# TensorE issue order in the FFN phases: gate-broadcast matmuls relative to the second-layer matmuls

A Trainium2 kernel in raw Bass, reviewed for correctness before it was run.

## The reference

~~~python
import numpy as np
import jax
import jax.numpy as jnp
def _softmax(x, axis=-1):
    return jax.nn.softmax(x, axis=axis)
def _gelu(x):
    return jax.nn.gelu(x, approximate=True)
def _silu(x):
    return jax.nn.silu(x)
def _sigmoid(x):
    return jax.nn.sigmoid(x)
def _layernorm(x, axis=-1, eps=1e-05):
    m = jnp.mean(x, axis=axis, keepdims=True)
    v = jnp.var(x, axis=axis, keepdims=True)
    return (x - m) / jnp.sqrt(v + eps)
def _scatter_add(tgt, idx, src, axis=0):
    return tgt.at[idx].add(src)
def _segment_sum(src, seg, n):
    return jax.ops.segment_sum(src, seg, n)
kernel_name = 'mk_macaron_d1_jaxref_r8_69a994'
def setup_inputs(seed: int=0):
    np.random.seed(seed)
    _w = jnp.asarray
    def _L0_attn_setup():
        import jax, jax.numpy as jnp
        import numpy as np
        EMBED_DIM = 128
        LAMBDA_INIT = 0.8
        EPS = 1e-05
        key = jax.random.key(seed)
        ks = jax.random.split(key, 8)
        D = EMBED_DIM
        x = jax.random.normal(ks[0], (4, 256, D), dtype=jnp.float32)
        s = 1.0 / np.sqrt(D)
        w_q12 = jax.random.uniform(ks[1], (D, 2 * D), jnp.float32, -s, s)
        w_k12 = jax.random.uniform(ks[2], (D, 2 * D), jnp.float32, -s, s)
        w_v = jax.random.uniform(ks[3], (D, D), jnp.float32, -s, s)
        lambda_q1 = 0.1 * jax.random.normal(ks[4], (D,), jnp.float32)
        lambda_k1 = 0.1 * jax.random.normal(ks[5], (D,), jnp.float32)
        lambda_q2 = 0.1 * jax.random.normal(ks[6], (D,), jnp.float32)
        lambda_k2 = 0.1 * jax.random.normal(ks[7], (D,), jnp.float32)
        return {'x': x, 'w_q12': w_q12, 'w_k12': w_k12, 'w_v': w_v, 'lambda_q1': lambda_q1, 'lambda_k1': lambda_k1, 'lambda_q2': lambda_q2, 'lambda_k2': lambda_k2}
    _L0_attn_in = _L0_attn_setup()
    def _L0_ffn_setup():
        import jax, jax.numpy as jnp
        import numpy as np
        DIM = 128
        INTER = 128
        E = 8
        TOPK = 2
        ROUTE_SCALE = 1.0
        SHARED_INTER = 256
        B, S = (4, 256)
        def _moe_forward(x, gate_w, gate_b, w1, b1, w3, b3, w2, b2, ws1, bs1, ws3, bs3, ws2, bs2):
            Bq, Sq, D = x.shape
            xt = x.reshape(-1, D)
            logits = (xt @ gate_w.T + gate_b).astype(jnp.float32)
            scores = jax.nn.softmax(logits, axis=-1)
            top_w, top_i = jax.lax.top_k(scores, TOPK)
            weights = (top_w * ROUTE_SCALE).astype(x.dtype)
            gate_dense = jnp.sum(jax.nn.one_hot(top_i, E, dtype=x.dtype) * weights[..., None], axis=1)
            def expert(w1e, b1e, w3e, b3e, w2e, b2e):
                h = jax.nn.silu(xt @ w1e.T + b1e) * (xt @ w3e.T + b3e)
                return h @ w2e.T + b2e
            outs = jax.vmap(expert)(w1, b1, w3, b3, w2, b2)
            y = jnp.einsum('etd,te->td', outs, gate_dense)
            z = jax.nn.silu(xt @ ws1.T + bs1) * (xt @ ws3.T + bs3) @ ws2.T + bs2
            return (y + z).reshape(Bq, Sq, D)
        key = jax.random.key(seed)
        ks = jax.random.split(key, 10)
        def w(k, shape, scale=0.02):
            return jax.random.normal(k, shape, jnp.float32) * scale
        return {'x': jax.random.normal(ks[0], (B, S, DIM), jnp.float32), 'gate_w': w(ks[1], (E, DIM)), 'gate_b': jnp.zeros((E,), jnp.float32), 'w1': w(ks[2], (E, INTER, DIM)), 'b1': jnp.zeros((E, INTER), jnp.float32), 'w3': w(ks[3], (E, INTER, DIM)), 'b3': jnp.zeros((E, INTER), jnp.float32), 'w2': w(ks[4], (E, DIM, INTER)), 'b2': jnp.zeros((E, DIM), jnp.float32), 'ws1': w(ks[5], (SHARED_INTER, DIM)), 'bs1': jnp.zeros((SHARED_INTER,), jnp.float32), 'ws3': w(ks[6], (SHARED_INTER, DIM)), 'bs3': jnp.zeros((SHARED_INTER,), jnp.float32), 'ws2': w(ks[7], (DIM, SHARED_INTER)), 'bs2': jnp.zeros((DIM,), jnp.float32)}
    _L0_ffn_in = _L0_ffn_setup()
    _d = {'L0_attn_x': _L0_attn_in['x'], 'L0_attn_w_q12': _L0_attn_in['w_q12'], 'L0_attn_w_k12': _L0_attn_in['w_k12'], 'L0_attn_w_v': _L0_attn_in['w_v'], 'L0_attn_lambda_q1': _L0_attn_in['lambda_q1'], 'L0_attn_lambda_k1': _L0_attn_in['lambda_k1'], 'L0_attn_lambda_q2': _L0_attn_in['lambda_q2'], 'L0_attn_lambda_k2': _L0_attn_in['lambda_k2'], 'L0_ffn_gate_w': _L0_ffn_in['gate_w'], 'L0_ffn_gate_b': _L0_ffn_in['gate_b'], 'L0_ffn_w1': _L0_ffn_in['w1'], 'L0_ffn_b1': _L0_ffn_in['b1'], 'L0_ffn_w3': _L0_ffn_in['w3'], 'L0_ffn_b3': _L0_ffn_in['b3'], 'L0_ffn_w2': _L0_ffn_in['w2'], 'L0_ffn_b2': _L0_ffn_in['b2'], 'L0_ffn_ws1': _L0_ffn_in['ws1'], 'L0_ffn_bs1': _L0_ffn_in['bs1'], 'L0_ffn_ws3': _L0_ffn_in['ws3'], 'L0_ffn_bs3': _L0_ffn_in['bs3'], 'L0_ffn_ws2': _L0_ffn_in['ws2'], 'L0_ffn_bs2': _L0_ffn_in['bs2']}
    _x0 = _d['L0_attn_x']
    _d['L0_attn_x'] = jax.random.normal(jax.random.fold_in(jax.random.key(seed), 1), (1, 2048, 128), dtype=_x0.dtype)
    del _x0
    return _d
def reference(L0_attn_x, L0_attn_w_q12, L0_attn_w_k12, L0_attn_w_v, L0_attn_lambda_q1, L0_attn_lambda_k1, L0_attn_lambda_q2, L0_attn_lambda_k2, L0_ffn_gate_w, L0_ffn_gate_b, L0_ffn_w1, L0_ffn_b1, L0_ffn_w3, L0_ffn_b3, L0_ffn_w2, L0_ffn_b2, L0_ffn_ws1, L0_ffn_bs1, L0_ffn_ws3, L0_ffn_bs3, L0_ffn_ws2, L0_ffn_bs2):
    def _L0_attn_ref(x, w_q12, w_k12, w_v, lambda_q1, lambda_k1, lambda_q2, lambda_k2):
        import jax, jax.numpy as jnp
        import numpy as np
        EMBED_DIM = 128
        LAMBDA_INIT = 0.8
        EPS = 1e-05
        D = x.shape[-1]
        scale = D ** (-0.25)
        q12 = jnp.einsum('bsd,de->bse', x, w_q12)
        k12 = jnp.einsum('bsd,de->bse', x, w_k12)
        q1, q2 = jnp.split(q12, 2, axis=-1)
        k1, k2 = jnp.split(k12, 2, axis=-1)
        v = jnp.einsum('bsd,de->bse', x, w_v)
        attn1 = jnp.einsum('bqd,bkd->bqk', q1, k1) * scale
        attn2 = jnp.einsum('bqd,bkd->bqk', q2, k2) * scale
        lam1 = jnp.exp(jnp.sum(lambda_q1 * lambda_k1))
        lam2 = jnp.exp(jnp.sum(lambda_q2 * lambda_k2))
        lam_full = lam1 - lam2 + LAMBDA_INIT
        diff = jax.nn.softmax(attn1, axis=-1) - lam_full * jax.nn.softmax(attn2, axis=-1)
        out = jnp.einsum('bqk,bkd->bqd', diff, v)
        rms = jnp.sqrt(jnp.mean(out * out, axis=-1, keepdims=True) + EPS)
        return out / rms * (1.0 - LAMBDA_INIT)
    def _L0_ffn_ref(x, gate_w, gate_b, w1, b1, w3, b3, w2, b2, ws1, bs1, ws3, bs3, ws2, bs2):
        import jax, jax.numpy as jnp
        import numpy as np
        DIM = 128
        INTER = 128
        E = 8
        TOPK = 2
        ROUTE_SCALE = 1.0
        SHARED_INTER = 256
        B, S = (4, 256)
        def _moe_forward(x, gate_w, gate_b, w1, b1, w3, b3, w2, b2, ws1, bs1, ws3, bs3, ws2, bs2):
            Bq, Sq, D = x.shape
            xt = x.reshape(-1, D)
            logits = (xt @ gate_w.T + gate_b).astype(jnp.float32)
            scores = jax.nn.softmax(logits, axis=-1)
            top_w, top_i = jax.lax.top_k(scores, TOPK)
            weights = (top_w * ROUTE_SCALE).astype(x.dtype)
            gate_dense = jnp.sum(jax.nn.one_hot(top_i, E, dtype=x.dtype) * weights[..., None], axis=1)
            def expert(w1e, b1e, w3e, b3e, w2e, b2e):
                h = jax.nn.silu(xt @ w1e.T + b1e) * (xt @ w3e.T + b3e)
                return h @ w2e.T + b2e
            outs = jax.vmap(expert)(w1, b1, w3, b3, w2, b2)
            y = jnp.einsum('etd,te->td', outs, gate_dense)
            z = jax.nn.silu(xt @ ws1.T + bs1) * (xt @ ws3.T + bs3) @ ws2.T + bs2
            return (y + z).reshape(Bq, Sq, D)
        return _moe_forward(x, gate_w, gate_b, w1, b1, w3, b3, w2, b2, ws1, bs1, ws3, bs3, ws2, bs2)
    x = L0_attn_x
    x = x + 0.5 * _L0_ffn_ref(_layernorm(x, axis=-1), L0_ffn_gate_w, L0_ffn_gate_b, L0_ffn_w1, L0_ffn_b1, L0_ffn_w3, L0_ffn_b3, L0_ffn_w2, L0_ffn_b2, L0_ffn_ws1, L0_ffn_bs1, L0_ffn_ws3, L0_ffn_bs3, L0_ffn_ws2, L0_ffn_bs2)
    x = x + _L0_attn_ref(_layernorm(x, axis=-1), L0_attn_w_q12, L0_attn_w_k12, L0_attn_w_v, L0_attn_lambda_q1, L0_attn_lambda_k1, L0_attn_lambda_q2, L0_attn_lambda_k2)
    x = x + 0.5 * _L0_ffn_ref(_layernorm(x, axis=-1), L0_ffn_gate_w, L0_ffn_gate_b, L0_ffn_w1, L0_ffn_b1, L0_ffn_w3, L0_ffn_b3, L0_ffn_w2, L0_ffn_b2, L0_ffn_ws1, L0_ffn_bs1, L0_ffn_ws3, L0_ffn_bs3, L0_ffn_ws2, L0_ffn_bs2)
    return x
_drawn_inputs = setup_inputs
def setup_inputs(seed=0):
    import zlib
    import numpy as np
    out = dict(_drawn_inputs(seed))
    spreads = {'L0_ffn_gate_b': (0.0, 0.577),
     'L0_ffn_b1': (0.0, 0.8),
     'L0_ffn_b3': (0.0, 0.8),
     'L0_ffn_b2': (0.0, 0.363),
     'L0_ffn_bs1': (0.0, 0.8),
     'L0_ffn_bs3': (0.0, 0.8),
     'L0_ffn_bs2': (0.0, 0.1)}
    factors = {'L0_attn_lambda_q1': 8.0,
     'L0_attn_lambda_q2': 6.757,
     'L0_attn_lambda_k2': 3.026,
     'L0_ffn_gate_w': 3.004,
     'L0_ffn_w1': 8.0,
     'L0_ffn_w3': 8.0,
     'L0_ffn_w2': 8.0,
     'L0_ffn_ws1': 6.398,
     'L0_ffn_ws3': 6.324,
     'L0_ffn_ws2': 5.778}
    for name, (base, spread) in spreads.items():
        noise = np.random.default_rng([zlib.crc32(name.encode()), seed]).standard_normal(out[name].shape)
        drawn = base * np.exp(spread * noise) if base else spread * noise
        out[name] = jnp.asarray(drawn.astype(out[name].dtype))
    for name, factor in factors.items():
        out[name] = (out[name] * factor).astype(out[name].dtype)
    return out
~~~

## The kernel before

This version passed the check below.

Parts that the change does not touch are left out, as marked.

~~~python
from contextlib import ExitStack
import concourse.bass as bass
from concourse import mybir
from concourse.alu_op_type import AluOpType as ALU
F32 = mybir.dt.float32
F32R = mybir.dt.float32r
ACT = mybir.ActivationFunctionType
AX_X = mybir.AxisListType.X
P = 128
TOP = 2
def macaron(nc, x_in, w_units, cols_in, gate_b, b2_rows, attn_w, lambdas, out):
    T, D = x_in.shape
    E = gate_b.shape[1]
    NT = T // P
    BT = 4
    BLK = BT * P
    NB = NT // BT
    NU = w_units.shape[1] // (3 * P)
    NSH = NU - E
    GT_ = 2
    GRP = GT_ * P
    NG = NT // GT_
    CH = BLK
    NCH = T // CH
    HALF = T // 2
    assert D == P and T == NB * BLK and NCH == 4 and NB * 2 == NG
    SCALE = float(D) ** -0.25
    EPS = 1e-5
    LAMBDA_INIT = 0.8
    LAG = 3
    HR = 4
    WR = 3
    WCH = 2
    NWC = NU // WCH
    ONE, LOW = 2 * E, 32
    GR = LOW + E + 1
    BHI, BLO = 2 * E + 1, E + 1
    with ExitStack() as ctx:
        def sb(name, shape, dt=F32):
            return ctx.enter_context(nc.sbuf_tensor(name, shape, dt))
        def sem(name):
            return ctx.enter_context(nc.semaphore(name))
        WORD = 4
        ARENA = (5 * 2 * BT * GRP + (2 * HR + WR + 1) * BLK + 3 * T) * WORD
# ... lines 45 to 48 left out
        xt_low = [sb(f"xt_low{i}", [P, T], F32R) for i in range(2)]
        w_high = sb("w_high", [P, NU, 3, P], F32R)
        w_low = sb("w_low", [P, NU, 3, P], F32R)
        v_high = sb("v_high", [P, NT, D], F32R)
        v_low = sb("v_low", [P, NT, D], F32R)
        gates_t = sb("gates_t", [P, T], F32R)
        gate_rows = sb("gate_rows", [P, (NT - 1) * GR + P])
        pick = sb("pick", [P, E, P], F32R)
        q_high = sb("q_high", [P, 2, 2 * GRP], F32R)
        q_low = sb("q_low", [P, 2, 2 * GRP], F32R)
# ... lines 59 to 63 left out
        ident = sb("ident", [P, P])
        cols = sb("cols", [P, 2 * NU + E])
        b1 = lambda u: cols[:, u:u + 1]
        b3 = lambda u: cols[:, NU + u:NU + u + 1]
        gb = sb("gb", [P, E])
        rank = sb("rank", [P, E])
        CONSTS = {"exponent": -0.5, "1/D": 1.0 / D, "EPS": EPS}
# ... lines 71 to 100 left out
        CHUNK = 2 * BT * GRP
        dt_parts, w = at("dt_parts", [P, 7, 2, BT, GRP], 0, F32R)
        assert w == 5 * CHUNK + 2 * HR * BLK
        h_ring, w = at("h_ring", [P, HR, 2, BLK], 5 * CHUNK, F32R)
        gated_ring, w = at("gated_ring", [P, WR, BLK], w)
        out_s, w = at("out_s", [P, BLK], w)
        p_rows, _ = at("p_rows", [P, 3, T], w)
        silu_ring, w = at("silu_ring", [P, 2, BLK], w)
        prod_ring, w = at("prod_ring", [P, 2, BLK], w)
        w_raw, w = at("w_raw", [P, NU, 3, P], 0)
        aw_raw, w = at("aw_raw", [P, 5, P], w)
        aw_high, w = at("aw_high", [P, 5, P], w, F32R)
# ... lines 113 to 123 left out
        slots = [ctx.enter_context(nc.psum_tensor(f"slot{i}", [P, 2 * BLK], F32)) for i in range(2)]
        bank = {i: ctx.enter_context(nc.psum_tensor(f"bank{i}", [P, BLK], F32)) for i in range(4, 8)}
        single = bank[7]
        ps_h1 = lambda u: slots[0][:, (u % 2) * BLK:(u % 2 + 1) * BLK]
        ps_h3 = lambda u: slots[1][:, (u % 2) * BLK:(u % 2 + 1) * BLK]
        out_bank = lambda b: 4 + b % 2
        gate_bank = lambda ph, b: 5 if (ph, b) == (2, 0) else 7
        FFN_TURN, SIDE_TURN = 6, 5
        dt_bank = lambda c: 4 + 2 * (c % 2)
        score_chunk = lambda c: slots[c // 2][:, (c % 2) * CH:(c % 2 + 1) * CH]
        OWN = 1
        SC = 2
        ORDER = 'ABs0123'
        DORDER = '0r1l23mcABe'
        LATE = ("q", "xt", "logits", "o", "gates")
# ... lines 139 to 147 left out
        out_stored = sem("out_stored")
        pool_const = sem("pool_const")
        w_high_done, w_low_done = sem("w_high_done"), sem("w_low_done")
        gw_high_done, gw_low_done = sem("gw_high_done"), sem("gw_low_done")
# ... lines 152 to 155 left out
        xt_high_done, xt_low_done = sem("xt_high_done"), sem("xt_low_done")
        z_ready, ez_done, gate_rows_ready, gates_t_done = (sem(n) for n in ("z_ready", "ez_done", "gate_rows_ready", "gates_t_done"))
        h1_full, h3_full, gb_full = sem("h1_full"), sem("h3_full"), sem("gb_full")
        silu_done, prod_done, gated_done = sem("silu_done"), sem("prod_done"), sem("gated_done")
        h_high_done, h_low_done, second_done = sem("h_high_done"), sem("h_low_done"), sem("second_done")
        out_full, out_s_done = sem("out_full"), sem("out_s_done")
# ... lines 162 to 168 left out
        dt_high_done, dt_low_done = sem("dt_high_done"), sem("dt_low_done")
        o_full, o_s_done, o_tok_done, ssq_done = (sem(n) for n in ("o_full", "o_s_done", "o_tok_done", "ssq_done"))
        factor_ready = sem("factor_ready")
        dve_chain, pool_chain, cleared = sem("dve_chain"), sem("pool_chain"), sem("cleared")
# ... lines 173 to 175 left out
        XT = (0, 1, 0)
        norm_no = lambda ph, b: ph * NB + b
        unit_no = lambda ph, u: (ph // 2) * NB * NU + u
        gated_no = lambda ph, u: (ph // 2) * NB * E + (u // NU) * E + max(u % NU - NSH, 0)
        BATCHES = [(0, 0, BT), (0, BT, BT), (0, 2 * BT, 2 * BT), (2, 0, 2 * BT), (2, 2 * BT, 2 * BT)]
        STAGES = 20
        logits_no = lambda ph, b: (ph // 2) * NB + b
        def released(kind, *at):
# ... lines 184 to 187 left out
            if kind == "gates":
                return gates_t_done, (at[0] // 2) * NB + at[1] + 1
            if kind == "out":
                return ffn_added, (at[0] // 2) * NB + at[1] + 1
# ... lines 192 to 198 left out
        def attention_side(t, f):
            if (t, f) == (0, 0):
                yield "v", NB - 1
            n = 2 * t + f
            if n % 4 == 0 and n // 4 + 1 < NG:
                yield "q", n // 4 + 1
            g, r = divmod(n - 10, 4)
            for kind, at in (("o", 0), ("add_a", 1), ("add_b", 2)):
                gg = g if r == at else -1
                if 0 <= gg < NG:
                    yield kind, gg
            b, r = divmod(n - 16, 8)
            for kind, at in (("norm_a", 0), ("norm_b", 1), ("xt", 3), ("logits", 5)):
                if r == at and 0 <= b < NB:
                    yield kind, 2, b
            first = n - 30
# ... lines 215 to 222 left out
        def side(ph, s):
# ... lines 224 to 230 left out
                if s == 12:
                    yield "attention_weights",
                if s == A_STEP:
                    yield "a",
                for b, steps in FIRST_NORMS.items():
                    if s in steps:
                        yield ("norm_a", "norm_b", "xt", "logits")[steps.index(s)], 0, b
                for k, at in ((1, FIRST_NORMS[1][3]), (2, FIRST_NORMS[3][3])):
                    if s == at:
                        yield "stages", k, 0, 2
                        yield "exp", k
                if s in FIRST_GATES:
                    yield "gates", 0, FIRST_GATES.index(s)
            if ph == 2:
                if s <= 13:
                    t, f = divmod(2 * NT + s, 2)
                    yield "attention", t, f
                if s == 13:
                    yield "stages", 4, 0, 2
                    yield "exp", 4
                if s in (21, 23):
                    yield "gates", 2, 2 + (s - 21) // 2
            for b in range(NB):
                first = NU * (b + 1) + LAG
                steps = (first, first + 2, first + 2, first + 4, first + 6)
                if b == NB - 1:
                    steps = (first, first, first + 1, first + 2)
                for kind, at in zip(("out_s", "out", "norm_a", "norm_b", "xt"), steps):
                    if s == at and kind in ("out_s", "out"):
                        yield kind, ph, b
                    elif s == at and ph == 0:
                        yield kind, 1, b
            if ph == 0:
                if s in (40, 41, 44):
                    yield "v", (40, 41, 44).index(s)
                if s == 42:
                    yield "q", 0
        def spread_stages(ph, s, place):
            for k, first in SPREAD[ph]:
                i = 4 * (s - first) + place + 2
                if 2 <= i < STAGES:
                    yield k, i
        A_STEP = 31
        FIRST_NORMS = {1: (-1, -1, 0, 3), 2: (2, 4, 6, 8), 3: (5, 7, 9, 13)}
        FIRST_GATES = (1, 11, 21, 23)
        SPREAD = {0: ((1, 5), (2, 15)), 2: ((4, 15),)}
        FFN_STEPS = {0: NB * NU + LAG + 3, 2: NB * NU + LAG + 1}
        block = ctx.enter_context(nc.Block())
        @block.tensor
        def _(pe):
            last_use = {}
            def bank_free(i):
                if i in last_use:
                    pe.wait_ge(*released(*last_use[i]))
            def use(i, *name):
                bank_free(i)
                use_at[name] = len(use_at), i
                last_use[i] = name
                return bank[i]
            def three(o_ap, stationary, moving, start=True, stop=True):
                (sh, sl), (mh, ml) = stationary, moving
                nc.tensor.matmul(o_ap, sh, mh, start=start, stop=False)
                nc.tensor.matmul(o_ap, sl, mh, start=False, stop=False)
                return nc.tensor.matmul(o_ap, sh, ml, start=False, stop=stop)
            def turn(ps, src, n):
                for j in range(n):
                    last = nc.tensor.transpose(ps[:, j * P:(j + 1) * P], src(j), ident[:])
                last.then_inc(turn_full, 1)
            def wait_xt(ph, b):
                pe.wait_ge(xt_high_done, norm_no(ph, b) + 1)
                pe.wait_ge(xt_low_done, norm_no(ph, b) + 1)
            def xt_parts(ph, a, n):
                return xt_high[XT[ph]][:, a:a + n], xt_low[XT[ph]][:, a:a + n]
            def side_work(i, kind, *at):
                if kind == "xt":
                    ps = use(i, "xt", *at)
                    pe.wait_ge(xn_ready, norm_no(*at) + 1)
                    turn(ps, lambda j: xn[:, j, :], BT)
                if kind == "logits":
                    ph, b = at
                    ps = use(i, "logits", *at)
                    wait_xt(ph, b)
                    for j in range(BT):
                        last = three(ps[:, j * E:(j + 1) * E], xt_parts(ph, (b * BT + j) * P, P), (gw_high[:], gw_low[:]))
                    last.then_inc(turn_full, 1)
                if kind == "gates":
                    ph, b = at
                    ps = use(i, "gates", *at)
                    k = [k for k, (p, t0, n) in enumerate(BATCHES) if p == ph and t0 <= b * BT < t0 + n][0]
                    pe.wait_ge(gate_rows_ready, k + 1)
                    turn(ps, lambda j: gate_rows[:, (b * BT + j) * GR:(b * BT + j) * GR + P], BT)
                if kind == "out":
                    ps = use(i, "out", *at)
                    pe.wait_ge(out_s_done, (at[0] // 2) * NB + at[1] + 1)
                    turn(ps, lambda j: out_s[:, j * P:(j + 1) * P], BT)
                if kind == "a":
                    ps = use(i, "a")
                    pe.wait_ge(aw_low_done, 1)
                    for h in range(2):
                        last = three(ps[:, h * P:(h + 1) * P], (aw_high[:, h, :], aw_low[:, h, :]),
                                     (aw_high[:, 2 + h, :], aw_low[:, 2 + h, :]))
                    last.then_inc(turn_full, 1)
                if kind == "v":
                    b, = at
                    ps = use(i, "v", b)
                    wait_xt(1, b)
                    for j in range(BT):
                        last = three(ps[:, j * P:(j + 1) * P], xt_parts(1, (b * BT + j) * P, P),
                                     (aw_high[:, 4, :], aw_low[:, 4, :]))
                    last.then_inc(turn_full, 1)
                if kind == "q":
                    g, = at
                    ps = use(i, "q", g)
                    wait_xt(1, g // 2)
                    pe.wait_ge(a_low_done, 1)
                    for h in range(2):
                        last = three(ps[:, h * GRP:(h + 1) * GRP], (a_high[:, h, :], a_low[:, h, :]),
                                     xt_parts(1, g * GRP, GRP))
                    last.then_inc(turn_full, 1)
                if kind == "o":
                    g, = at
                    ps = use(i, "o", g)
                    turn(ps, lambda j: o_s[:, j * P:(j + 1) * P], GT_)
                if kind == "attention":
                    attention_half(i, *at)
            def ffn(ph):
                for s in range(FFN_STEPS[ph]):
                    b, e = divmod(s, NU)
                    n = unit_no(ph, s)
                    if s < NB * NU:
                        xt_block = xt_parts(ph, b * BLK, BLK)
                        if ph == 0 and b == 0 and e % WCH == 0:
                            pe.wait_ge(w_low_done, e // WCH + 1)
                        if e == 0:
                            wait_xt(ph, b)
                        if ph == 2 and s < 2:
                            pe.wait_ge(exp_done, NCH * (2 * NT - 1) + s + 1)
                        elif n >= 2:
                            pe.wait_ge(silu_done, n - 1)
                        three(ps_h1(n), (w_high[:, e, 0, :], w_low[:, e, 0, :]), xt_block).then_inc(h1_full, 1)
                        if ph == 2 and s < 2:
                            pe.wait_ge(exp_done, NCH * (2 * NT - 1) + s + 3)
                        elif n >= 2:
                            pe.wait_ge(prod_done, n - 1)
                        three(ps_h3(n), (w_high[:, e, 1, :], w_low[:, e, 1, :]), xt_block).then_inc(h3_full, 1)
                        if e >= NSH:
                            g = gated_no(ph, s)
                            i = gate_bank(ph, b)
                            if e == NSH:
                                pe.wait_ge(gates_t_done, (ph // 2) * NB + b + 1)
                                bank_free(i)
                            if (ph, b, e) == (0, 0, NSH):
                                pe.wait_ge(pool_const, 7)
                            if (ph, b, e) == (2, 1, NSH):
                                pe.wait_ge(o_s_done, NG)
                            if g:
                                pe.wait_ge(gated_done, g)
                            nc.tensor.matmul(bank[i][:], pick[:, e - NSH, :], gates_t[:, b * BLK:(b + 1) * BLK],
                                             start=True, stop=True).then_inc(gb_full, 1)
                    r = s - LAG
                    if 0 <= r < NB * NU:
                        rb, re = divmod(r, NU)
                        rn = unit_no(ph, r)
                        ps = bank[out_bank(rb)]
                        if re == 0:
                            ob = (ph // 2) * NB + rb
                            if (ph, rb) == (2, 0):
                                bank_free(out_bank(0))
                            elif (ph, rb) == (2, 1):
                                pe.wait_ge(gated_done, gated_no(2, NU))
                            elif ob >= 2:
                                pe.wait_ge(out_s_done, ob - 1)
                        pe.wait_ge(h_high_done, rn + 1)
                        pe.wait_ge(h_low_done, rn + 1)
                        three(ps[:], (w_high[:, re, 2, :], w_low[:, re, 2, :]), (h_high(rn), h_low(rn)),
                              start=(re == 0), stop=False).then_inc(second_done, 1)
                        if re == NU - 1:
                            if (ph, rb) == (0, 0):
                                pe.wait_ge(b2_low_done, 1)
                            nc.tensor.matmul(ps[:], b2_st[:], gates_t[:, rb * BLK:(rb + 1) * BLK],
                                             start=False, stop=True).then_inc(out_full, 1)
                    for work in side(ph, s):
                        side_work(FFN_TURN, *work)
            def scores(t, h):
                g = (t // GT_) % 2
                a = h * GRP + (t % GT_) * P
                if h == 0 and t % GT_ == 0:
                    pe.wait_ge(q_high_done, t // GT_ + 1)
                    pe.wait_ge(q_low_done, t // GT_ + 1)
                for c in range(NCH):
                    if 2 * t + h >= 1:
                        pe.wait_ge(exp_done, NCH * (2 * t + h - 1) + c + 1)
                    if (t, h, c) == (0, 0, 2):
                        side_work(FFN_TURN, "xt", 1, NB - 1)
                    if (t, h, c) == (0, 0, 3):
                        wait_xt(1, NB - 1)
                    three(score_chunk(c), (q_high[:, g, a:a + P], q_low[:, g, a:a + P]),
                          xt_parts(1, c * CH, CH)).then_inc(scores_full, 1)
            def times_v(g, c):
                if c == 0:
                    if g:
                        pe.wait_ge(o_s_done, g)
                    if g == 0:
                        pe.wait_ge(v_high_done, NB)
                        pe.wait_ge(v_low_done, NB)
                pe.wait_ge(dt_high_done, NCH * (GT_ * g + 1) + c + 1)
                pe.wait_ge(dt_low_done, NCH * (GT_ * g + 1) + c + 1)
                for j in range(BT):
                    k = BT * c + j
                    last = three(single[:, 0:GRP], (v_high[:, k, :], v_low[:, k, :]),
                                 (dt_parts[:, dt_chunk(g, c), 0, j, :], dt_parts[:, dt_chunk(g, c), 1, j, :]),
                                 start=(k == 0), stop=(k == NT - 1))
                if c == NCH - 1:
                    last.then_inc(o_full, 1)
            def attention_half(i, t, f):
                d, chunks = turned_behind(t, f)
                for c in chunks:
                    ps = use(dt_bank(c), "dt", d, c)
                    pe.wait_ge(*diff_done(d, c))
                    turn(ps, lambda j: p_rows[:, d % 2, (BT * c + j) * P:(BT * c + j + 1) * P], BT)
                g, c = divmod(2 * t + f - 6, NCH)
                if 0 <= g < NG:
                    times_v(g, c)
                for work in attention_side(t, f):
                    if work[0] == "o":
                        pe.wait_ge(o_s_done, work[1] + 1)
                    side_work(i, *work)
            pe.wait_ge(pool_const, 2)
            side_work(FFN_TURN, "xt", 0, 0)
            pe.wait_ge(gw_low_done, 1)
            side_work(FFN_TURN, "logits", 0, 0)
            ffn(0)
            for t in range(NT):
                for f in range(2):
                    scores(t, f)
                    attention_half(SIDE_TURN, t, f)
            ffn(2)
        def turned(eng, *name):
            k, i = use_at[name]
            eng.wait_ge(turn_full, k + 1)
            return bank[i]
        @block.scalar
        def _(act):
            def copy(o_ap, i_ap, scale=1.0):
                return nc.scalar.activation(o_ap, i_ap, ACT.Copy, scale=scale)
            def weights(c):
                act.wait_ge(w_in_s[c], 16)
                copy(w_high[:, c * WCH:(c + 1) * WCH, :, :], w_raw[:, c * WCH:(c + 1) * WCH, :, :]).then_inc(w_high_done, 1)
            def side_work(kind, *at):
                if kind == "weights":
                    weights(*at)
                if kind == "attention_weights":
                    act.wait_ge(aw_in_s, 16)
                    copy(aw_high[:], aw_raw[:]).then_inc(aw_high_done, 1)
                if kind == "xt":
                    ph, b = at
                    ps = turned(act, "xt", ph, b)
                    copy(xt_high[XT[ph]][:, b * BLK:(b + 1) * BLK], ps[:]).then_inc(xt_high_done, 1)
                if kind == "exp":
                    k, = at
                    _, t0, n = BATCHES[k]
                    act.wait_ge(z_ready, k + 1)
                    nc.scalar.activation(ez[:, t0:t0 + n, :], z[:, t0:t0 + n, :], ACT.Exp).then_inc(ez_done, 1)
                    if k == 2:
                        act.wait_ge(lam_ready, 1)
                        nc.scalar.activation(lam_e[:], lam_s[:], ACT.Exp).then_inc(lam_exp, 1)
                if kind == "gates":
                    ph, b = at
                    ps = turned(act, "gates", ph, b)
                    if (ph, b) == (0, 0):
                        act.wait_ge(cleared, 2)
                    copy(gates_t[0:GR, b * BLK:(b + 1) * BLK], ps[0:GR, :]).then_inc(gates_t_done, 1)
                if kind == "a":
                    ps = turned(act, "a")
                    copy(a_high[:].rearrange("p h c -> p (h c)"), ps[:, 0:2 * P], scale=SCALE).then_inc(a_high_done, 1)
                if kind == "out_s":
                    ph, b = at
                    ob = (ph // 2) * NB + b
                    act.wait_ge(out_full, ob + 1)
                    if ob:
                        act.wait_ge(ffn_added, ob)
                    copy(out_s[:], bank[out_bank(b)][:], scale=0.5).then_inc(out_s_done, 1)
                if kind == "v":
                    b, = at
                    ps = turned(act, "v", b)
                    copy(v_high[:, b * BT:(b + 1) * BT, :], ps[:].rearrange("p (t d) -> p t d", t=BT)).then_inc(v_high_done, 1)
                if kind == "q":
                    g, = at
                    ps = turned(act, "q", g)
                    copy(q_high[:, g % 2, :], ps[:]).then_inc(q_high_done, 1)
                if kind == "o":
                    g, = at
                    ps = turned(act, "o", g)
                    if g:
                        act.wait_ge(attn_added, g)
                    copy(o_tok[:].rearrange("p t d -> p (t d)"), ps[:, 0:GRP]).then_inc(o_tok_done, 1)
                    act.wait_ge(o_tok_done, g + 1)
                    for j in range(GT_):
                        if j:
                            act.wait_ge(ssq_done, GT_ * g + j)
                        nc.scalar.activation(o_s[:, 0:D], o_tok[:, j, :], ACT.Square,
                                             accum_out=ssq[:, j:j + 1]).then_inc(ssq_done, 1)
                if kind == "attention":
                    attention_half(*at)
            def ffn(ph):
                for s in range(FFN_STEPS[ph]):
                    n = unit_no(ph, s)
                    if s < NB * NU:
                        act.wait_ge(h1_full, n + 1)
                        if n >= 2:
                            act.wait_ge(prod_done, n - 1)
                        if (ph, s) == (2, 0):
                            act.wait_ge(turn_full, use_at["dt", NT - 2, 1][0] + 1)
                        nc.scalar.activation(silu_s(n), ps_h1(n), ACT.Silu, bias=b1(s % NU)).then_inc(silu_done, 1)
                    r = s - 1
                    if 0 <= r < NB * NU:
                        rn = unit_no(ph, r)
                        if r % NU < NSH:
                            act.wait_ge(prod_done, rn + 1)
                        else:
                            act.wait_ge(gated_done, gated_no(ph, r) + 1)
                        if rn >= HR:
                            act.wait_ge(second_done, rn - HR + 1)
                        copy(h_high(rn), gated(rn)).then_inc(h_high_done, 1)
                    for work in side(ph, s):
                        side_work(*work)
            def dt_copy(t, c):
# ... lines 558 to 560 left out
            def exp(t, h, k):
                if t >= NT:
                    return
                if k == 0:
                    act.wait_ge(neg_m_ready, 2 * t + h + 1)
                if h == 0 and t >= 2:
                    act.wait_ge(turn_full, use_at["dt", t - 2, k][0] + 1)
                if h == 1 and t >= 1:
                    act.wait_ge(*diff_done(t - 1, k))
                keys = slice(k * CH, (k + 1) * CH)
# ... lines 571 to 573 left out
            def attention_half(t, f):
                def scale_p2():
                    if f == 0 and 1 <= t <= NT:
                        keys = slice(SC * CH, T)
                        act.wait_ge(neg_c_ready, t)
# ... lines 579 to 589 left out
                g, c = divmod(2 * t + f - 6, NCH)
                if 0 <= g < NG and c == NCH - 1:
                    act.wait_ge(o_full, g + 1)
                    if g:
                        act.wait_ge(ssq_done, GT_ * g)
                    copy(o_s[:], single[:, 0:GRP]).then_inc(o_s_done, 1)
                for work in attention_side(t, f):
                    side_work(*work)
            act.wait_ge(cols_in_s, 16)
            copy(gw_high[:], cols[:, 2 * NU:2 * NU + E]).then_inc(gw_high_done, 1)
            weights(0)
            weights(1)
            act.wait_ge(b2_in_s, 32)
            act.wait_ge(pool_const, 5)
            copy(b2_st[0:BHI, :], b2_raw[0:BHI, :]).then_inc(b2_high_done, 1)
            copy(b2_high[LOW:LOW + BLO, :], b2_raw[LOW:LOW + BLO, :]).then_inc(b2_high_done, 1)
# ... lines 606 to 614 left out
        def _(pool):
            nc.gpsimd.memset(ident[:], 0.0).then_inc(pool_const, 1)
            pool.wait_ge(pool_const, 1)
            nc.gpsimd.affine_select(out=ident[:], in_=ident[:], compare_op=ALU.not_equal, fill=1.0, base=0,
                                    pattern=[[-1, P]], channel_multiplier=1).then_inc(pool_const, 1)
            for name in CONSTS:
                last = nc.gpsimd.memset(const[name], CONSTS[name])
            last.then_inc(pool_const, 1)
            nc.gpsimd.memset(gate_rows[:], 1.0).then_inc(pool_const, 1)
            nc.gpsimd.memset(raw(b2_st[:]), 0.0).then_inc(pool_const, 1)
            pool.wait_ge(cleared, 1)
            for i, first in enumerate((0, E)):
                if i:
                    pool.wait_ge(pool_const, 6)
                nc.gpsimd.affine_select(out=pick[:], in_=raw(pick[:]), compare_op=ALU.not_equal, fill=1.0, base=-first,
                                        pattern=[[-1, E], [0, P]], channel_multiplier=1).then_inc(pool_const, 1)
            count = [0]
            def then(ins):
# ... lines 633 to 677 left out
            def attention_half(t, f):
                if f == 0 and 1 <= t <= NT:
                    i = (t - 1) % 2
                    pool.wait_ge(neg_c_ready, t)
# ... lines 682 to 694 left out
            def ffn(ph):
                for s in range(FFN_STEPS[ph]):
                    r = s - 1
                    if 0 <= r < NB * NU:
                        rn = unit_no(ph, r)
                        pool.wait_ge(h_high_done, rn + 1)
                        low(h_low(rn), gated(rn), h_high(rn)).then_inc(h_low_done, 1)
                    for work in side(ph, s):
                        side_work(*work)
            pool.wait_ge(pool_const, 3)
            side_work("norm_a", 0, 0)
            pool.wait_ge(gw_high_done, 1)
            low(gw_low[:], cols[:, 2 * NU:2 * NU + E], gw_high[:]).then_inc(gw_low_done, 1)
            weights(0)
            side_work("norm_a", 0, 1)
# ... lines 710 to 716 left out
        def _(dve):
# ... lines 718 to 778 left out
            def side_work(kind, *at):
# ... lines 780 to 806 left out
                if kind == "xt":
                    ph, b = at
                    tok = slice(b * BLK, (b + 1) * BLK)
                    ps = turned(dve, "xt", ph, b)
                    dve.wait_ge(xt_high_done, norm_no(ph, b) + 1)
# ... lines 812 to 819 left out
                if kind == "stages":
                    k, lo, hi = at
                    if (k, lo) == (0, 2):
                        dve.wait_ge(pool_const, 4)
                    for i in range(lo, hi):
                        gate_stage(k, i)
# ... lines 826 to 869 left out
            def ffn(ph):
                for s in range(FFN_STEPS[ph]):
                    n = unit_no(ph, s)
                    if s < NB * NU:
                        b, e = divmod(s, NU)
                        g = gated_no(ph, s)
                        gate_stages(ph, s, 0)
                        dve.wait_ge(h3_full, n + 1)
                        dve.wait_ge(silu_done, n + 1)
                        if e < NSH and n >= WR:
                            dve.wait_ge(h_low_done, n - WR + 1)
                        nc.vector.scalar_tensor_tensor(gated(n) if e < NSH else prod_s(n), ps_h3(n), b3(e), silu_s(n),
                                                       ALU.add, ALU.mult).then_inc(prod_done, 1)
                        gate_stages(ph, s, 1)
                        if e >= NSH:
                            dve.wait_ge(prod_done, n + 1)
                            dve.wait_ge(gb_full, g + 1)
                            if n >= WR:
                                dve.wait_ge(h_low_done, n - WR + 1)
                            nc.vector.tensor_tensor(gated(n), bank[gate_bank(ph, b)][:], prod_s(n), ALU.mult).then_inc(gated_done, 1)
                        gate_stages(ph, s, 2)
                    for work in side(ph, s):
# ... lines 892 to 900 left out
            def chunk_max(t, h, c):
                if c == 0 and 2 * t + h:
                    dve.wait_ge(neg_m_ready, 2 * t + h)
                dve.wait_ge(scores_full, NCH * (2 * t + h) + c + 1)
                did("max", nc.vector.tensor_reduce(maxes[:, c:c + 1], score_chunk(c), AX_X, ALU.max))
            def row_max(t, h):
                after("max")
                nc.vector.tensor_reduce(neg_m[:, t % 2, h:h + 1], maxes[:], AX_X, ALU.max, negate=True).then_inc(neg_m_ready, 1)
            def ratio(t):
                i = t % 2
# ... lines 911 to 923 left out
            def attention_half(t, f):
                new = f == 0 and 1 <= t <= NT
                d, chunks = turned_behind(t, f)
                for k in DORDER:
                    if k in "0123" and t < NT:
                        chunk_max(t, f, int(k))
                    if k == "m" and t < NT:
                        row_max(t, f)
                    if k == "r" and new:
                        ratio(t - 1)
                    if k == "c" and new:
                        combine(t - 1)
                    if k == "A":
# ... lines 937 to 941 left out
                    if k in "el":
                        if k == "l":
                            tt, ff = divmod(2 * t + f - 1, 2)
                        else:
                            tt, ff = t, f
                        if tt >= 0 and (t < NT or k == "e"):
                            for work in attention_side(tt, ff):
                                if (work[0] in LATE) == (k == "l"):
                                    side_work(*work)
                if t >= NT:
                    for work in attention_side(t, f):
                        if work[0] in LATE:
                            side_work(*work)
            nc.vector.memset(raw(pick[:]), 0.0).then_inc(cleared, 1)
            nc.vector.memset(raw(gates_t[:]), 0.0).then_inc(cleared, 1)
            for e in range(E):
                last = nc.vector.memset(rank[:, e:e + 1], float(E - e))
# ... lines 959 to 1003 left out
def kernel(L0_attn_x, L0_attn_w_q12, L0_attn_w_k12, L0_attn_w_v, L0_attn_lambda_q1, L0_attn_lambda_k1,
# ... lines 1005 to 1009 left out
    B, T, D = L0_attn_x.shape
    S = L0_ffn_ws1.shape[0] // P
# ... lines 1012 to 1028 left out
    args = [nc.dram_tensor(k, a.shape, mybir.dt.from_np(a.dtype), kind="ExternalInput").ap() for k, a in ins.items()]
    result = nc.dram_tensor("result", (T, D), F32, kind="ExternalOutput").ap()
# ... lines 1031 to 1034 left out
~~~

## The change

In each FFN step TensorE runs the first-layer matmuls of unit s, the second-layer matmuls of unit s - LAG, and the broadcast of one expert's gate row into a PSUM bank. The change moves the broadcast, with all its waits, behind the second-layer matmuls of the same step. TensorE can then spend the time until `gated_done` reaches `g` on second-layer work whose operands are normally ready. The arithmetic, the buffers and the semaphore counts are meant to stay the same.

~~~diff
--- before.py
+++ after.py
@@ -372,22 +372,8 @@
                             pe.wait_ge(exp_done, NCH * (2 * NT - 1) + s + 3)
                         elif n >= 2:
                             pe.wait_ge(prod_done, n - 1)
                         three(ps_h3(n), (w_high[:, e, 1, :], w_low[:, e, 1, :]), xt_block).then_inc(h3_full, 1)
-                        if e >= NSH:
-                            g = gated_no(ph, s)
-                            i = gate_bank(ph, b)
-                            if e == NSH:
-                                pe.wait_ge(gates_t_done, (ph // 2) * NB + b + 1)
-                                bank_free(i)
-                            if (ph, b, e) == (0, 0, NSH):
-                                pe.wait_ge(pool_const, 7)
-                            if (ph, b, e) == (2, 1, NSH):
-                                pe.wait_ge(o_s_done, NG)
-                            if g:
-                                pe.wait_ge(gated_done, g)
-                            nc.tensor.matmul(bank[i][:], pick[:, e - NSH, :], gates_t[:, b * BLK:(b + 1) * BLK],
-                                             start=True, stop=True).then_inc(gb_full, 1)
                     r = s - LAG
                     if 0 <= r < NB * NU:
                         rb, re = divmod(r, NU)
                         rn = unit_no(ph, r)
@@ -408,8 +394,22 @@
                             if (ph, rb) == (0, 0):
                                 pe.wait_ge(b2_low_done, 1)
                             nc.tensor.matmul(ps[:], b2_st[:], gates_t[:, rb * BLK:(rb + 1) * BLK],
                                              start=False, stop=True).then_inc(out_full, 1)
+                    if s < NB * NU and e >= NSH:
+                        g = gated_no(ph, s)
+                        i = gate_bank(ph, b)
+                        if e == NSH:
+                            pe.wait_ge(gates_t_done, (ph // 2) * NB + b + 1)
+                            bank_free(i)
+                        if (ph, b, e) == (0, 0, NSH):
+                            pe.wait_ge(pool_const, 7)
+                        if (ph, b, e) == (2, 1, NSH):
+                            pe.wait_ge(o_s_done, NG)
+                        if g:
+                            pe.wait_ge(gated_done, g)
+                        nc.tensor.matmul(bank[i][:], pick[:, e - NSH, :], gates_t[:, b * BLK:(b + 1) * BLK],
+                                         start=True, stop=True).then_inc(gb_full, 1)
                     for work in side(ph, s):
                         side_work(FFN_TURN, *work)
             def scores(t, h):
                 g = (t // GT_) % 2
~~~

## The check

The check is the build for the chip, then a run in the instruction-level simulator with its race detector on. The run must end, and the outputs must be finite and agree with the reference within bounds. The ways it can end:

A. it passes
B. a data race: two accesses to the same memory (SBUF, PSUM or DRAM) that nothing orders, a PSUM bank conflict among them
C. a semaphore race: a wait that different increments can meet, or an increment or clear that is not ordered with a wait and can change what the wait sees
D. deadlock or hang: instructions wait on each other for ever, whether the build finds the cycle, the simulator stops, or the run times out
E. NaN or inf turns up in an output or on the way
F. wrong values: finite, but they differ from the reference by more than the check allows
G. a read of memory that was never written or still holds another tile's data, or an access out of bounds
H. the build refuses the kernel: no space, an operand or instruction that the hardware rules do not allow, or a check of the builder such as low-precision accumulation
I. the chip stops the program with an error

## The review, before the run

Sizes: NU = 10, NSH = 2, NB = 4, LAG = 3, HR = 4, WR = 3. A step was h1(s), h3(s), gate(s), second(s-3), side. It is now h1, h3, second(s-3), gate(s), side. Only gate and second swap, so there are two questions: a new cycle, or a second matmul that leaned on a wait gate used to make.

**Deadlock, steady state.** second(s-3) waits for `h_high_done` and `h_low_done` of unit s-3.
- ScalarE writes that high part in its step s-2, after silu(s-2) and after `second_done` for unit s-7.
- Pool writes the low part in its step s-2.
- Both need DVE's gated(s-3), which needs gate(s-3). TensorE issued that three steps earlier.
- Side work in the way belongs to step s-3 or earlier. DVE can run through side(s-1) without gate(s). No path leads back to gate(s).

**Deadlock at the extra waits in front of second.**
- `bank_free(out_bank(0))` in phase 2 falls at s=3, with the least slack. The last bank-4 use is a `dt` turn from side(2) or earlier. DVE and ScalarE drain it in the same attention half, since each walks `turned_behind(t, f)`. DVE reaches side(2) needing only gate(2), and step 2 has no second because r = -1.
- `gated_no(2, NU)` = 32 + 8 + 0 = 40 is waited for at s=13. Gates 32..39 were issued at s=2..9.
- `out_s_done, ob - 1` concerns a block whose `out_s` ran ten steps earlier.
- `b2_low_done` is waited for at s=12, now before gate(12). `b2_high` is made in ScalarE's prologue. The low part's code is not shown. It would have to sit behind DVE's step-12 gated work to close a cycle.

**Waits second might have borrowed.**
- The closing matmul reads `gates_t` of block rb at s = 10rb+12. Its `gates_t_done` wait was made at s = 10rb+2; the wait now behind it concerns block rb+1.
- `b2_st` is covered by `b2_low_done`.
- Bank 5 as block 1's output in phase 2 was formerly also covered by gate(13)'s `gated_done` >= 41. The explicit wait for 40 is enough: it covers all eight DVE reads of block 0's broadcasts.
- `o_s_done, NG` protects bank 7, which second never writes.

**PSUM.** The broadcast uses bank 7, or bank 5 for (2,0). Outputs use banks 4 and 5. In phase 2, bank 5 takes broadcasts at s=2..9 and opens its output group at s=13. No `start=True` falls into an open accumulation group. Each broadcast still waits for `gated_done` >= g before overwriting.

**Arena aliases.** `dt_parts` overlaps `h_ring`, and `silu_ring`/`prod_ring` overlap `p_rows`. Their writers are held, directly or through other semaphores, by `h1_full`, `h3_full` or `turn_full`, which keep their place against the side work. None waits for `gb_full` itself. After the move `gb_full` implies more finished TensorE work, not less. Consumers of `second_done` and `out_full` touch `h_ring`, `gated_ring`, `out_s` and banks 4/5.

**Counts and guards.** Each phase still issues 32 broadcasts and 32 `gb_full` increments. The guard `s < NB * NU and e >= NSH` stops the tail s=40..45 from issuing extras. `b`, `e` and `s` are not rebound by the second block, which uses `rb`, `re`, `rn`, `ps` and `ob`. `g` and `i` are set afresh. `use_at` numbering is untouched because the broadcast never calls `use`.

**First trips.** gate(2) in either phase has no second before it. `pool_const` >= 7 and `bank_free(5)` therefore act exactly as before.

**Numerics.** Operands and accumulation order within each bank are the same.

Least trusted place: phase 2, s=3, where `bank_free(4)` now stands before gate(3). It is safe only if the last bank-4 `dt` chunk is drained by side(2).

A 0.93, B 0.02, C 0.01, D 0.03, E 0.002, F 0.004, G 0.002, H 0.001, I 0.001

Forecast: A

## The result

The version passed the check.

## Which parts matter

Each of these was run through the same check:

- the change without its part at lines 376 to 389 (from `if e >= NSH:`) of the kernel before: failed with a data race ("PsumBankConflict: PSUM bank conflict (core 0): DVE READ(bank7) and the earlier PE WRITE(bank7) both use PSUM bank 7, partitions 0-31, and nothing orders them: the earlier instruction is PE instruction #44 and engine DVE is only synchronized with PE instructions through #43. Two engines may not access one 2048-byte PSUM bank within the same 32-partition quadrant at the same time, reads included and whether or not their bytes overlap (here partitions 0-127 on PE and 0-127 on DVE): the bank is one single-ported RAM per partition and the hardware does not ar")
- the change without its part at lines 412 to 412 (from `for work in side(ph, s):`) of the kernel before: deadlocked ("DeadlockException: Deadlock detected! / simulate(): machine quiescent with 25 timeline(s) still parked — deadlock: /   core 0 I-172: parked on DeviceAcquire { device: Engine { engine: PE, component: WAIT_STAGE }, role: OTHER, parts: DeviceParts { mask: 65535, mode: 0 } }")

## Why

**What the part-out runs decide.** The change is one move, and both halves are needed.

Keeping the old broadcast as well as the new one fails with a PSUM bank conflict on bank 7. DVE waits `dve.wait_ge(gb_full, g + 1)`, which for g=0 is one increment, and the first copy supplies it. The second copy writes the bank with nothing ordering it against DVE's read. Counting the shown lines up to s=2, TensorE issues 16 opening instructions, 10 in step 0, 10 in step 1 and 6 first-layer matmuls. The two broadcasts are then numbers 43 and 44, which fits "PE instruction #44 ... only synchronized with PE instructions through #43". At s=2 there is no second-layer work between them, since r = -1.

Dropping the new copy leaves no broadcast. In code order, DVE's wait for `gb_full` first comes at s=2, and no shown instruction then increments it. This is a missing producer, not a cycle. By the shown lines ScalarE stops after silu(3), on `gated_done`, and TensorE stops at h3 of unit 5, on `prod_done` >= 4. Of these places the message confirms only an instruction parked at the PE wait stage.

**No cycle in the passing order.** At step s TensorE now waits for `h_high_done` and `h_low_done` of unit s-3 before it issues gate(s). Those need gated(s-3), which for an expert unit needs gate(s-3), and that came three TensorE steps earlier. The copies sit in step s-2 of ScalarE and Pool (`r = s - 1`). `LAG = 3` carries the move. With LAG = 0 the second-layer matmul of an expert unit would stand in front of the broadcast it depends on (not run). In this kernel LAG = 0 would hang in the old order too, since ScalarE copies unit s only after silu(s+1).

**Waits that used to come first.** Second-layer work in a step could formerly lean on that step's gate waits, so each has to be covered elsewhere.
- Bank 5 in phase 2 holds block 0's broadcasts and then block 1's output, opened at s=13. The line `pe.wait_ge(gated_done, gated_no(2, NU))` asks for 40, all of block 0's reads. The gate in step 12 also waits for 40, and still comes earlier.
- The closing matmul of block rb reads `gates_t` at s = 10rb+12. Its own `gates_t_done` wait was made at s = 10rb+2. The wait that moved concerns block rb+1.

**PSUM accumulation.** A broadcast has `start=True`, which the Trainium skill (PSUM — Partial Sum Buffer) says clears the accumulate bits of its whole bank in the quadrants written. Broadcasts use bank 7, or bank 5 for (2, 0), while that block accumulates in bank 4. A broadcast sharing the open output bank would have lost a partial sum (not run).

**Counts.** The guard `s < NB * NU and e >= NSH` gives 32 broadcasts per phase. Without its first half, tail steps with e >= 2 would carry extra broadcasts for a block 4 that does not exist (not run).

**Not settled.** No run shown isolates any of these waits. The code behind `b2_low_done` and `turned_behind` is left out, so the absence of a cycle there rests on the passing run.

## On a chip

The pass does not show that the move saves time; nothing shown measures either order. The Trainium skill's page on PSUM says the chip neither arbitrates nor stalls a bank collision but reports an error, so a chip run rests on the same `gb_full` and `gated_done` ordering that the simulator checked.

## The review in hindsight

The forecast of A was right. The deciding step was tracing second(s-3) back to gate(s-3), "TensorE issued that three steps earlier", together with asking which waits the second-layer matmuls might have borrowed from the gate block.

The bank 5 item was closed with the right number, 40. It overlooked that the gate in step 12 makes the same wait one step earlier, so that place had more cover than the review gave it. The conclusion does not change.

The place named as least trusted, `bank_free(4)` at s=3 in phase 2, passed. The use that this wait refers to is in side(2) or earlier, because side(3) comes later in TensorE's program. That its consumers drain it without needing gate(3) depends on `turned_behind` and on consumer code that is left out, so it could not be closed from the printed lines. The review was open about the unseen `b2_low_done` producer.

## What to carry to other kernels

When a producer moves behind other waiting work in the same engine's program, trace each wait now in front of it back to the trip whose producer it needs; a pipeline lag can break the cycle, but check that no engine on the way back needs work that now stands behind the wait. Then list the waits that used to come first and check that the overtaking work still has its own. A moved instruction that increments a semaphore must appear exactly once: here a second copy gave a PSUM bank conflict, and a missing copy left the run deadlocked.
